# A change to a kernel

A Trainium2 kernel in raw Bass. Each change is traced through the code before it is run; then its result is given, and at the end why.

## The inputs

From the reference program:

~~~python
kernel_name = 'mk_gnn_ffn_d1_gnn_r8_6b59af'
~~~

The reference program's inputs, by name, type and shape:

~~~text
x: float32 [1250, 512]
src: int32 [20000]
dst: int32 [20000]
L0_gnn_Wq: float32 [512, 2048]
L0_gnn_bq: float32 [2048]
L0_gnn_Wk: float32 [512, 2048]
L0_gnn_bk: float32 [2048]
L0_gnn_Wv: float32 [512, 2048]
L0_gnn_bv: float32 [2048]
L0_gnn_Wskip: float32 [512, 2048]
L0_gnn_bskip: float32 [2048]
L0_gnn_Wlin: float32 [2048, 512]
L0_gnn_blin: float32 [512]
L0_gnn_gamma: float32 [512]
L0_gnn_beta: float32 [512]
L0_ffn_and_w1: float32 [160, 160]
L0_ffn_and_b1: float32 [160]
L0_ffn_and_w2: float32 [160, 160]
L0_ffn_and_b2: float32 [160]
L0_ffn_or_w1: float32 [160, 160]
L0_ffn_or_b1: float32 [160]
L0_ffn_or_w2: float32 [160, 160]
L0_ffn_or_b2: float32 [160]
L0_ffn_xor_w1: float32 [160, 160]
L0_ffn_xor_b1: float32 [160]
L0_ffn_xor_w2: float32 [160, 160]
L0_ffn_xor_b2: float32 [160]
~~~

## The kernel

This version passes the check below. Parts that the changes do not touch are left out, as marked.

~~~python
from contextlib import ExitStack
import numpy as np
import concourse.bass as bass
from concourse import mybir
F32 = mybir.dt.float32
F32R = mybir.dt.float32r
BF16 = mybir.dt.bfloat16
F16 = mybir.dt.float16
I32 = mybir.dt.int32
U16 = mybir.dt.uint16
U8 = mybir.dt.uint8
ALU = mybir.AluOpType
ACT = mybir.ActivationFunctionType
AX_X = mybir.AxisListType.X
N = 1250
E = 20000
D = 512
H = 4
P = 128
R = 125
NT = N // R
ET = E // R
KC = D // P
GT = 2
GC = GT * R
NG = NT // GT
RESULTS = 3
RING = 6
MARGIN = 2
SCALE = 1.0 / float(np.sqrt(D))
MASKED = 1.0e30
EPS = 1e-5
BANK = 512
HID = 160
FEAT = 6
ROUND = 12582912.0
LO_HI_OUT = 80
G_PROD, M_PROD, K_PROD = range(3)
LAST_G = 3 * (H - 1)
COLS = [(0, 512), (512, 512), (1024, N - 1024)]
PLANES = 3
NP = -(-N // PLANES)
PT_GROUPS = [(0, 4), (4, 4), (8, 2)]
def window(d):
    share = ET // NT
    return range(max(0, share * d - MARGIN), min(ET, share * (d + 1) + MARGIN))
def part(d, i):
    w = window(d)
    return w[len(w) * i // KC:len(w) * (i + 1) // KC]
def operands(p):
    h, kind = divmod(p, 3)
    return [5 * h + 2 * kind + i for i in range(2 if kind < K_PROD else 1)]
def graph_layer(nc, x, src, dst, weights, bias_cols, blin, gamma, beta, mlp_w1, mlp_w2, mlp_b2, out):
    mats = nc.dram_tensor("products", [2 * H, P, 2, KC, D], F32).ap()
    with ExitStack() as ctx:
        at = [(nc.sbuf_base + 63) // 64 * 64]
        sizes = {F32: 4, F32R: 4, I32: 4, BF16: 2, F16: 2, U16: 2}
        def put(name, shape, dt):
            t = nc.alloc_sbuf_tensor_at(name, shape, dt, offset=at[0])
            at[0] += (int(np.prod(shape[1:])) * sizes[dt] + 31) // 32 * 32
            return t
        def sem(name):
            return ctx.enter_context(nc.semaphore(name))
        xT = [put(f"xT_{s}", [P, KC, N], F32R) for s in ("hi", "lo")]
        count = put("count", [P, NT, PLANES * NP + 1], U16)
        acc = put("acc", [P, NT, D], F32)
# ... lines 67 to 100 left out
        prod = [prod_parts[:, s] for s in range(2)]
        onehot_src = [put(f"onehot_src{i}", [P, N if i == 0 else NP + 1], BF16) for i in range(RING)]
        onehot_dst = [put(f"onehot_dst{i}", [P, R], BF16) for i in range(RING)]
        node_id = put("node_id", [P, N], F16)
# ... lines 105 to 122 left out
        tail_at = at[0]
        mbuf = put("mbuf", [P, 2, KC, D], F32R)
        gbuf = put("gbuf", [P, 2, KC, D], F32R)
        tT = [put(f"tT{i}", [P, 2, KC, GC], F32R) for i in range(2)]
# ... lines 127 to 146 left out
        ps_s = ctx.enter_context(nc.psum_tensor("ps_s", [P, 3 * BANK], F32))
        ps_t = ctx.enter_context(nc.psum_tensor("ps_t", [P, 2, BANK], F32))
        ps_o = ctx.enter_context(nc.psum_tensor("ps_o", [P, BANK], F32))
        ps_r = ctx.enter_context(nc.psum_tensor("ps_r", [P, 2, BANK], F32))
        wbank = [ps_t[:, 0, :], ps_t[:, 1, :], ps_o[:, :], ps_r[:, 0, :]]
        ps_brow = ps_r[0:4, 1, :]
        ps_uv = ps_s[0:2 * H, BANK:3 * BANK].rearrange("p (a n) -> p a n", a=2)
        ps_uvT = [ps_s[:, BANK * (1 + a):BANK * (1 + a) + KC * 2 * H] for a in range(2)]
        ps_bcast = [ps_s[0:R, 2 * BANK:3 * BANK], ps_r[0:R, 1, :]]
        ps_cd = ps_s[0:R, 0:NT * 2 * H].rearrange("p (t s h) -> p t h s", s=2, h=H)
        ps_cc = ps_s[0:R, NT * 2 * H:NT * 2 * H + H]
# ... lines 158 to 183 left out
        count_final = sem("count_final")
        rot_done, rot_hi, rot_free = sem("rot_done"), sem("rot_hi"), sem("rot_free")
        scores_done, mask_ready, top_ready, shift_ready, nbias_ready, exp_done, prob_ready, zcl_ready = (
            sem("scores_done"), sem("mask_ready"), sem("top_ready"), sem("shift_ready"),
            sem("nbias_ready"), sem("exp_done"), sem("prob_ready"), sem("zcl_ready"))
        zinv_ready = sem("zinv_ready")
        pt_done, pt_hi, pt_free = sem("pt_done"), sem("pt_hi"), sem("pt_free")
        out_ps, acc_ready = sem("out_ps"), sem("acc_ready")
        tail_step = sem("tail_step")
        h_var, h_rstd, h_norm, h_res = sem("h_var"), sem("h_rstd"), sem("h_norm"), sem("h_res")
        z_var, z_rstd, z_norm = sem("z_var"), sem("z_rstd"), sem("z_norm")
        feat_ready, featT_ready, z_final, o_ready = (sem("feat_ready"), sem("featT_ready"), sem("z_final"),
                                                     sem("o_ready"))
        block = ctx.enter_context(nc.Block())
        def last_use(n):
            h, m = divmod(n, 5)
            return 3 * h + (0, 0, 1, 2, 2)[m]
        fill = {}
        for last in (False, True):
            c = NT
            for k in range(NT + 6):
                if last and 0 <= k - 5 < NT:
                    fill[last, "hid", k - 5] = c
                    c += 2
                if k % 2 and k < NT - 1:
                    fill[last, "t", k] = c
                    c += 2
                if last and 0 <= k - 4 < NT:
                    fill[last, "feat", k - 4] = c
                    c += 1
        def side_fills(last, k):
            if k % 2 and k < NT - 1:
                return [(fill[last, "t", k] + half, k // 2 + 1, half) for half in range(2)]
            if not last and k in (NT, NT + 1):
                return [(8 + k, 0, k - NT)]
            return []
        def g0_row(h):
            return g0[:, bass.ds(h, 1), :].rearrange("p h k -> p (h k)")
        def g0_col(h, c):
            return g0[:, bass.ds(h, 1), c]
        def cd_col(h, d):
            return cd[0:R, d, bass.ds(h, 1)]
        def rot(h, local):
            return 2 + 20 * h + local
        @block.sync
        def _(sp):
            sp.dma_start(edge_i[0:R, 0, :], src).then_inc(edges_in, 16)
            sp.dma_start(edge_i[0:R, 1, :], dst).then_inc(edges_in, 16)
            for n in range(5 * H):
                if n >= 2:
                    sp.wait_ge(split_ready[n % 2], n // 2)
                sp.dma_start(stage[n % 2][:], weights[n % 5][n // 5]).then_inc(stage_in[n % 2], 16)
                if n == 1:
                    sp.dma_start(bcol[:], bias_cols).then_inc(bias_in, 16)
                    sp.dma_start(acc[0:R, :, :], x.rearrange("(t p) n -> p t n", p=R)).then_inc(x_in, 16)
                    sp.dma_start(srow_bc[0:R, :], blin.partition_broadcast(R)).then_inc(bias_in, 16)
            sp.wait_ge(prod_done, 12 * H)
            for i in range(KC):
                sp.wait_ge(prod_out[i], 32 * H)
            sp.dma_start(gbuf[:].bitcast(F32), mats[0]).then_inc(g_in, 16)
            sp.dma_start(mbuf[:].bitcast(F32), mats[1]).then_inc(m_in, 16)
            with sp.Fori(0, H - 1) as h:
                sp.wait_ge(rot_done, rot(h, 10))
                sp.dma_start(mbuf[:].bitcast(F32), mats[bass.ds(2 * h + 3, 1)][0]).then_inc(m_in, 16)
                sp.wait_ge(rot_done, rot(h, 18))
                sp.dma_start(gbuf[:].bitcast(F32), mats[bass.ds(2 * h + 2, 1)][0]).then_inc(g_in, 16)
            sp.wait_ge(rot_done, rot(H - 1, 10))
            sp.dma_start(gamma_bc[0:R, :], gamma.partition_broadcast(R)).then_inc(tail_in, 16)
            sp.dma_start(beta_bc[0:R, :], beta.partition_broadcast(R)).then_inc(tail_in, 16)
            sp.dma_start(w2_bc[0:R, :], mlp_w2.partition_broadcast(R)).then_inc(tail_in, 16)
            sp.dma_start(b2_bc[0:R, :], mlp_b2.partition_broadcast(R)).then_inc(tail_in, 16)
            for i in range(3):
                sp.dma_start(w1_raw[FEAT * i:FEAT * i + FEAT, :], mlp_w1).then_inc(tail_in, 16)
            for t in range(NT + 4):
                if t < NT:
                    if t >= 1:
                        sp.wait_ge(h_res, t)
                    sp.dma_start(xres[0:R, :], x[R * t:R * t + R, :]).then_inc(xres_in, 16)
                if t >= 4:
                    done = t - 4
                    sp.wait_ge(o_ready, done + 1)
                    sp.dma_start(out[R * done:R * done + R, :],
                                 acc[0:R, done, :]).then_inc(out_done, 16)
            sp.wait_ge(out_done, 16 * NT)
        @block.gpsimd
        def _(pool):
# ... lines 270 to 277 left out
            pool.wait_ge(pool_step, 6)
            nc.gpsimd.affine_select(out=ident[:], in_=ident[:], compare_op=ALU.not_equal, fill=1.0, base=0,
                                    pattern=[[-1, P]], channel_multiplier=1).then_inc(consts_ready, 1)
            nc.gpsimd.iota(bits_w[0:R, :], [[0, 4], [-1, 16]], base=16, channel_multiplier=0,
                           allow_small_or_imprecise_dtypes=True).then_inc(consts_ready, 1)
            nc.gpsimd.iota(nib_id[0:R, :], [[1, 16]], base=int(ROUND), channel_multiplier=0,
                           allow_small_or_imprecise_dtypes=True).then_inc(consts_ready, 1)
            nc.gpsimd.affine_select(out=sel[:, 0, :], in_=sel[:, 0, :], compare_op=ALU.is_ge, fill=1.0,
                                    base=-2, pattern=[[0, R]], channel_multiplier=1).then_inc(consts_ready, 1)
            nc.gpsimd.affine_select(out=sel[:, 1, :], in_=sel[:, 1, :], compare_op=ALU.is_ge, fill=1.0,
                                    base=1, pattern=[[0, R]], channel_multiplier=-1).then_inc(consts_ready, 1)
            def store_product(p, i):
                pool.wait_ge(prod_free, 4 * p + i + 1)
                pool.dma_start(mats[2 * (p // 3) + p % 3, :, :, i],
                               prod_parts[:, :, i, :].bitcast(F32)).then_inc(prod_out[i], 16)
            def split_lo(p):
                for n in operands(p):
                    if n % 2:
                        pool.wait_ge(hi_ready[1], n // 2 + 1)
                        nc.gpsimd.tensor_tensor(opnd[n % 4][1][:], stage[1][:], opnd[n % 4][0][:].bitcast(F32),
                                                ALU.subtract).then_inc(split_ready[1], 1)
            steps = [6]
            def link(ins):
                steps[0] += 1
                ins.then_inc(pool_step, 1)
                pool.wait_ge(pool_step, steps[0])
            def factors(t, ready):
                link(nc.gpsimd.tensor_scalar(veps[0:R, t], mv[0:R, t, 1], EPS, None, ALU.add))
                link(nc.gpsimd.tensor_tensor(rstd[0:R, t], veps[0:R, t], eps_pow[0:R, t], ALU.pow))
                link(nc.gpsimd.tensor_tensor(nmr[0:R, t], mv[0:R, t, 0], rstd[0:R, t], ALU.mult))
                nc.gpsimd.tensor_scalar(nmr[0:R, t], nmr[0:R, t], -1.0, None, ALU.mult).then_inc(ready, 1)
# ... lines 309 to 320 left out
            for base, way in ((-FEAT, 1), (2 * FEAT - 1, -1)):
                link(nc.gpsimd.affine_select(out=row_mask[:, 0:1], in_=row_mask[:, 0:1], compare_op=ALU.is_ge,
                                             fill=0.0, base=base, pattern=[[0, 1]], channel_multiplier=way))
            nc.gpsimd.tensor_scalar(row_mask[:, 1:2], row_mask[:, 0:1], -1.0, 1.0, ALU.mult,
                                    ALU.add).then_inc(rows_marked, 1)
# ... lines 326 to 345 left out
        def _(act):
            def split_hi(p, odd):
                for n in operands(p):
                    if n % 2 == odd:
                        act.wait_ge(stage_in[odd], 16 * (n // 2 + 1))
                        if n >= 4:
                            act.wait_ge(prod_done, 4 * last_use(n - 4) + 4)
                        nc.scalar.activation(opnd[n % 4][0][:], stage[odd][:], ACT.Copy).then_inc(hi_ready[odd], 1)
            def save_counts(d):
                act.wait_ge(onehot_used, sum(len(window(t)) for t in range(d + 1)))
                if d:
                    act.wait_ge(count_saved, (PLANES + 1) * d)
                nc.scalar.activation(packed[0:R, 0:NP], ps_s[0:R, 0:NP], ACT.Copy).then_inc(packed_ready, 1)
                act.wait_ge(packed_ready, d + 1)
                planes = packed[0:R, 0:NP].bitcast(U8).rearrange("p (n b) -> p b n", b=4)
                for b in range(PLANES + 1):
                    to = count[0:R, d, NP * b:NP * b + NP] if b < PLANES else onehot_src[0][0:R, NP + 1:2 * NP + 1]
                    nc.scalar.activation(to, planes[:, b, :], ACT.Copy,
                                         accum_out=planesum[0:R, d, b:b + 1]).then_inc(count_saved, 1)
            act.wait_ge(consts_ready, 1)
            nc.scalar.activation(ident_r[:], ident[:], ACT.Copy).then_inc(consts_ready, 1)
            def save_product_hi(p, i):
                h, kind = divmod(p, 3)
                if kind == K_PROD:
                    if h == H - 1:
                        act.wait_ge(prod_free, 4 * p + i + 1)
                        act.wait_ge(prod_out[i], 32 * H)
                        nc.scalar.activation(prod[0][:, i, :], acc[:, i, :], ACT.Copy).then_inc(prod_hi, 1)
                    return
                act.wait_ge(prod_done, 4 * p + i + 1)
                if p:
                    act.wait_ge(prod_out[i], 16 * (2 * h + kind))
                nc.scalar.activation(prod[0][:, i, :], wbank[i], ACT.Copy).then_inc(prod_hi, 1)
            split_hi(0, 0)
            split_hi(0, 1)
            save_counts(0)
            for p in range(3 * H):
                for i in range(KC):
                    save_product_hi(p, i)
                    if i < 2 and p + 1 < 3 * H:
                        split_hi(p + 1, 1 - i)
                    if p == 1:
                        act.wait_ge(ln_rstd, 1)
                        for t in range(NT * i // KC, NT * (i + 1) // KC):
                            nc.scalar.activation(acc[0:R, t, :], acc[0:R, t, :], ACT.Identity,
                                                 scale=rstd[0:R, t:t + 1],
                                                 bias=nmr[0:R, t:t + 1]).then_inc(xn_ready, 1)
                if p + 1 < NT:
                    save_counts(p + 1)
                if p == 1:
                    for t in range(NT):
                        act.wait_ge(xt_done, t + 1)
                        nc.scalar.activation(xT[0][:, :, R * t:R * t + R],
                                             wbank[t % 4][:, 0:KC * R].rearrange("p (k r) -> p k r", k=KC),
                                             ACT.Copy).then_inc(xt_hi, 1)
            def mask(d):
                nc.scalar.activation(maskb[0:R, :], count[0:R, d, 0:N], ACT.Relu, scale=-MASKED,
                                     bias=big[0:R, 0:1]).then_inc(mask_ready, 1)
            def rotating_hi(h, local, kind, a):
                r = rot(h, local)
                act.wait_ge(rot_done, r + 1)
                if kind == "y":
                    nc.scalar.activation(y[0:R, 0, a, :], ps_r[0:R, local % 2, :], ACT.Copy).then_inc(rot_hi, 1)
                    return
                g, half = a
                for j in range(2):
                    c = 2 * half + j
                    ins = nc.scalar.activation(tT[g % 2][:, 0, c, :], ps_r[:, local % 2, GC * j:GC * j + GC],
                                               ACT.Identity, bias=g0_now[:, c:c + 1])
                ins.then_inc(rot_hi, 1)
            def pt_high(h, d, groups):
                for j in groups:
                    a, w = PT_GROUPS[j]
                    m = 3 * (NT * h + d) + j
                    act.wait_ge(pt_done, m + 1)
                    nc.scalar.activation(pT[d % 2][0:R, 0, a:a + w, :],
                                         ps_t[0:R, (3 * d + j) % 2, 0:w * R].rearrange("p (k r) -> p k r", k=w),
                                         ACT.Copy).then_inc(pt_hi, 1)
            def tail(k):
                if 0 <= k - 2 < NT:
                    t = k - 2
                    act.wait_ge(h_rstd, t + 1)
                    normed(acc[0:R, t, :], t, h_norm)
            def tail_result(k):
                if 0 <= k - 4 < NT:
                    t = k - 4
                    act.wait_ge(z_rstd, t + 1)
                    if t >= RESULTS:
                        act.wait_ge(o_ready, t - RESULTS + 1)
                    normed(xz[t % RESULTS][0:R, :], t, z_norm)
            def normed(dst, t, ready):
                nc.scalar.activation(dst, acc[0:R, t, :], ACT.Identity, scale=rstd[0:R, t:t + 1],
                                     bias=nmr[0:R, t:t + 1]).then_inc(ready, 1)
            def take_g0(h):
                nc.scalar.activation(g0_now[:], g0_row(h), ACT.Copy).then_inc(g0_taken, 1)
                act.wait_ge(g0_taken, h + 1)
            act.wait_ge(g0_ready, 1)
            take_g0(0)
            for half in range(2):
                rotating_hi(0, half - 2, "t", (0, half))
            act.wait_ge(count_final, 1)
            mask(0)
            def head(h, last):
                for t in range(NT):
                    rotating_hi(h, t, "y", t)
                for d in range(NT + 4 if last else NT + 2):
                    n = NT * h + d
                    if last:
                        tail_result(d)
                    if 0 <= d - 2 < NT:
                        pt_high(h, d - 2, [2])
                    if d < NT:
                        act.wait_ge(nbias_ready, n + 1)
                        nc.scalar.activation(prob[d % 2][0:R, :], prob[d % 2][0:R, :], ACT.Exp, scale=SCALE,
                                             bias=nbias[0:R, d:d + 1]).then_inc(exp_done, 1)
                        if not (last and d == NT - 1):
                            act.wait_ge(top_ready, n + 2)
                            mask((d + 1) % NT)
                    if not last and d == NT:
                        take_g0(h + 1)
                    for local, g, half in side_fills(last, d):
                        rotating_hi(h, local, "t", (g, half))
                    if 0 <= d - 1 < NT:
                        pt_high(h, d - 1, [0, 1])
                    if last:
                        tail(d)
            with act.Fori(0, H - 1) as h:
                head(h, False)
            head(H - 1, True)
        @block.vector
        def _(dve):
            steps = [0]
            def link(ins):
                steps[0] += 1
                ins.then_inc(dve_step, 1)
                dve.wait_ge(dve_step, steps[0])
            def split_lo(p):
                for n in operands(p):
                    if n % 2 == 0:
                        dve.wait_ge(hi_ready[0], n // 2 + 1)
                        nc.vector.tensor_tensor(opnd[n % 4][1][:], stage[0][:], opnd[n % 4][0][:].bitcast(F32),
                                                ALU.subtract).then_inc(split_ready[0], 1)
            made = [0]
            def onehots(d, some):
                for t in some:
                    i = made[0]
                    if i >= RING:
                        dve.wait_ge(onehot_used, i - RING + 1)
                    nc.vector.tensor_scalar(onehot_src[i % RING][0:R, 0:NP], node_id[0:R, 0:NP],
                                            edge_p[0:R, 0, t:t + 1], edge_p[0:R, 1, t:t + 1],
                                            ALU.is_equal, ALU.mult)
                    nc.vector.tensor_scalar(onehot_dst[i % RING][0:R, :], node_id[0:R, R * d:R * d + R],
                                            edge_f[0:R, 1, t:t + 1], None, ALU.is_equal).then_inc(onehot_ready, 1)
                    made[0] += 1
            def skip_lo(i):
                dve.wait_ge(prod_hi, 8 * H + i + 1)
                nc.vector.tensor_tensor(prod[1][:, i, :], acc[:, i, :], prod[0][:, i, :].bitcast(F32),
                                        ALU.subtract).then_inc(ksplit_ready, 1)
            def save_product(p, some):
                h, kind = divmod(p, 3)
                for i in some:
                    dve.wait_ge(prod_done, 4 * p + i + 1)
                    if kind == K_PROD:
                        a = acc[:, i, :]
                        if h == 0:
                            ins = nc.vector.tensor_copy(a, wbank[i])
                        else:
                            ins = nc.vector.tensor_tensor(a, wbank[i], a, ALU.add)
                        ins.then_inc(prod_free, 1)
                        continue
                    dve.wait_ge(prod_hi, 4 * (2 * h + kind) + i + 1)
                    ins = nc.vector.tensor_tensor(prod[1][:, i, :], wbank[i], prod[0][:, i, :].bitcast(F32),
                                                  ALU.subtract)
# ... lines 519 to 538 left out
            for b in range(4):
                if b < 2:
# ... lines 541 to 543 left out
                    both = bcol[:, b, :].rearrange("p (h k) -> p h k", h=H)
                else:
                    hi, lo, both = bpart[:, :, 2 * b - 4], bpart[:, :, 2 * b - 3], bcol[:, b, :]
                link(nc.vector.tensor_copy(hi, both))
# ... lines 548 to 551 left out
            for p in range(3 * H):
# ... lines 553 to 594 left out
                if p == 1:
                    for t in range(NT):
                        dve.wait_ge(xt_hi, t + 1)
                        nc.vector.tensor_tensor(xT[1][:, :, R * t:R * t + R],
                                                wbank[t % 4][:, 0:KC * R].rearrange("p (k r) -> p k r", k=KC),
                                                xT[0][:, :, R * t:R * t + R].bitcast(F32),
                                                ALU.subtract).then_inc(xt_free, 1)
            dve.wait_ge(cd_done, 1)
# ... lines 603 to 625 left out
                    def rows_again(t):
                        nc.vector.tensor_scalar(onehot_src[0][0:R, :], node_id[0:R, :],
                                                edge_f[0:R, 0, bass.ds(t, 1)], None, ALU.is_equal)
                        nc.vector.tensor_scalar(onehot_dst[0][0:R, :], node_id[0:R, R * d:R * d + R],
                                                edge_f[0:R, 1, bass.ds(t, 1)], None,
                                                ALU.is_equal).then_inc(again_ready, 1)
# ... lines 632 to 634 left out
                        rows_again(t)
                    dve.wait_ge(again_used, ET * (d + 1))
                    nc.vector.tensor_reduce(rowsum[0:R, d:d + 1], ps_s[0:R, 0:N], AX_X, ALU.add)
                    nc.vector.tensor_copy(count[0:R, d, 0:N], ps_s[0:R, 0:N]).then_inc(again_saved, 1)
                dve.wait_ge(again_saved, NT)
            nc.vector.tensor_scalar(has[0:R, :], rowsum[0:R, :], 0.0, None, ALU.is_gt).then_inc(count_final, 1)
            dve.wait_ge(bcast_saved, 2)
            dve.wait_ge(count_final, 1)
            for t in range(NT):
                dve.wait_ge(skip_done, t + 1)
                bank = ps_o[0:R, :] if t % 2 == 0 else ps_r[0:R, 0, :]
                nc.vector.scalar_tensor_tensor(out=acc[0:R, t, :], in0=vrow_bc[0:R, :], scalar=has[0:R, t:t + 1],
                                               in1=bank, op0=ALU.mult, op1=ALU.add).then_inc(skip_free, 1)
                dve.wait_ge(skip_free, t + 1)
                nc.vector.tensor_tensor(acc[0:R, t, :], acc[0:R, t, :], srow_bc[0:R, :],
                                        ALU.add).then_inc(acc_ready, 1)
            def rotating_lo(h, local, kind, a, last=False):
                highs = local if kind == "y" or not last else NT + 2 * (a[0] - 1) + a[1]
                dve.wait_ge(rot_hi, rot(h, highs) + 1)
                if kind == "y":
                    nc.vector.tensor_tensor(y[0:R, 1, a, :], ps_r[0:R, local % 2, :],
                                            y[0:R, 0, a, :].bitcast(F32), ALU.subtract).then_inc(rot_free, 1)
                    return
                g, half, head = a
                for j in range(2):
                    c = 2 * half + j
                    ins = nc.vector.scalar_tensor_tensor(
                        out=tT[g % 2][:, 1, c, :], in0=ps_r[:, local % 2, GC * j:GC * j + GC],
                        scalar=g0_col(head, c), in1=tT[g % 2][:, 0, c, :].bitcast(F32),
                        op0=ALU.add, op1=ALU.subtract)
                ins.then_inc(rot_free, 1)
            def pt_low(h, d, groups):
                for j in groups:
                    a, w = PT_GROUPS[j]
                    m = 3 * (NT * h + d) + j
                    dve.wait_ge(pt_hi, m + 1)
                    nc.vector.tensor_tensor(pT[d % 2][0:R, 1, a:a + w, :],
                                            ps_t[0:R, (3 * d + j) % 2, 0:w * R].rearrange("p (k r) -> p k r", k=w),
                                            pT[d % 2][0:R, 0, a:a + w, :].bitcast(F32),
                                            ALU.subtract).then_inc(pt_free, 1)
            def add_out(h, d):
                n = NT * h + d
                dve.wait_ge(out_ps, n + 1)
                dve.wait_ge(zinv_ready, n + 1)
                nc.vector.scalar_tensor_tensor(out=acc[0:R, d, :], in0=ps_o[0:R, :], scalar=zinv[0:R, d:d + 1],
                                               in1=acc[0:R, d, :], op0=ALU.mult, op1=ALU.add).then_inc(acc_ready, 1)
            tails = [0]
            def chain(ins):
                tails[0] += 1
                ins.then_inc(tail_step, 1)
                dve.wait_ge(tail_step, tails[0])
            def moments(t, src, ready):
                chain(nc.vector.bn_stats(stats[0:R, t, :], src))
                nc.vector.bn_aggr(mv[0:R, t, :], stats[0:R, t, :]).then_inc(ready, 1)
# ... lines 689 to 699 left out
            s_gate = [small[0:R, 98 + i:99 + i] for i in range(2)]
            def split_w1():
                dve.wait_ge(tail_in, 7 * 16)
                dve.wait_ge(rows_marked, 1)
                chain(nc.vector.tensor_copy(w1_parts[:], w1_raw))
                chain(nc.vector.tensor_tensor(w1_raw, w1_raw, w1_parts[:].bitcast(F32), ALU.subtract))
                chain(nc.vector.tensor_scalar(w1_parts[:], w1_parts[:].bitcast(F32), row_mask[:, 1:2], None, ALU.mult))
                nc.vector.scalar_tensor_tensor(out=w1_parts[:], in0=w1_raw, scalar=row_mask[:, 0:1],
                                               in1=w1_parts[:].bitcast(F32), op0=ALU.mult,
                                               op1=ALU.add).then_inc(w1_ready, 1)
# ... lines 710 to 740 left out
            def feat_copy(t):
                local = fill[True, "feat", t]
                dve.wait_ge(rot_done, rot(H - 1, local) + 1)
                nc.vector.tensor_copy(featT[:], ps_r[0:3 * FEAT, local % 2, 0:2 * R].rearrange(
                    "p (r n) -> p r n", r=2)).then_inc(rot_free, 1)
            def results(t):
                z = xz[t % RESULTS]
                local = fill[True, "hid", t]
                for r in range(2):
                    dve.wait_ge(rot_done, rot(H - 1, local + r) + 1)
                    hid = ps_r[0:R, (local + r) % 2, 0:3 * HID]
                    for o in range(3):
                        h_o = hid[:, HID * o:HID * o + HID]
                        ins = nc.vector.scalar_tensor_tensor(out=h_o, in0=h_o, scalar=0.0,
                                                             in1=w2_bc[0:R, HID * o:HID * o + HID], op0=ALU.max,
                                                             op1=ALU.mult, accum_out=s_y[:, r, o:o + 1])
                    ins.then_inc(rot_free, 1)
                dve.wait_ge(rot_free, rot(H - 1, local + 1) + 1)
                chain(nc.vector.tensor_tensor(s_y, s_y, b2_bc[0:R, :].unsqueeze(1).broadcast_to([R, 2, 3]),
                                              ALU.add))
# ... lines 761 to 765 left out
                    ins = nc.vector.tensor_scalar(s_one[:, r, :], nib_id[0:R, :], s_sel[:, r:r + 1],
                                                  s_gate[t % 2], ALU.is_equal, ALU.mult)
                chain(ins)
                o = z[0:R, LO_HI_OUT:LO_HI_OUT + 32]
                nc.vector.tensor_tensor(o, o, hot, ALU.add).then_inc(z_final, 1)
            def tail(k):
                if 0 <= k - 4 < NT:
                    feat_copy(k - 4)
                if 0 <= k - 2 < NT:
                    dve.wait_ge(acc_ready, NT * H + k - 1)
                    moments(k - 2, acc[0:R, k - 2, :], h_var)
                if 0 <= k - 3 < NT:
                    dve.wait_ge(h_res, k - 2)
                    moments(k - 3, acc[0:R, k - 3, :], z_var)
            for half in range(2):
                rotating_lo(0, half - 2, "t", (0, half, 0))
            def head(h, last):
                for t in range(NT):
                    rotating_lo(h, t, "y", t, last)
                if last:
                    split_w1()
                for d in range(NT + 6 if last else NT + 2):
                    n = NT * h + d
                    if 0 <= d - 2 < NT:
                        pt_low(h, d - 2, [2])
                    if last and 0 <= d - 5 < NT:
                        results(d - 5)
                    if last and 0 <= d - 4 < NT:
                        features(d - 4)
                    if d < NT:
                        dve.wait_ge(scores_done, n + 1)
                        dve.wait_ge(mask_ready, n + 1)
                        nc.vector.memset(total[:], 0.0)
                        nc.vector.tensor_tensor_reduce(prob[d % 2][0:R, :], ps_s[0:R, 0:N], maskb[0:R, :], 1.0,
                                                       -0.1 * MASKED, ALU.subtract, ALU.max,
                                                       top[0:R, d:d + 1]).then_inc(top_ready, 1)
                        dve.wait_ge(top_ready, n + 2)
                        nc.vector.tensor_tensor(shift[0:R, d:d + 1], top[0:R, d:d + 1], cd_col(h, d),
                                                ALU.add).then_inc(shift_ready, 1)
                        dve.wait_ge(shift_ready, n + 1)
                        nc.vector.tensor_scalar(nbias[0:R, d:d + 1], cd_col(h, d), shift[0:R, d:d + 1],
                                                SCALE, ALU.subtract, ALU.mult).then_inc(nbias_ready, 1)
                    for local, g, half in side_fills(last, d):
                        rotating_lo(h, local, "t", (g, half, h if g else h + 1), last)
                    if d < NT:
                        dve.wait_ge(exp_done, n + 1)
                        nc.vector.tensor_tensor_reduce(prob[d % 2][0:R, :], prob[d % 2][0:R, :],
                                                       count[0:R, d, 0:N], 1.0, 0.0, ALU.mult, ALU.add,
                                                       zsum[0:R, d:d + 1]).then_inc(prob_ready, 1)
                        dve.wait_ge(prob_ready, n + 1)
                        nc.vector.tensor_scalar(zcl[0:R, d:d + 1], zsum[0:R, d:d + 1], 1.0e-30, None,
                                                ALU.max).then_inc(zcl_ready, 1)
                        dve.wait_ge(zcl_ready, n + 1)
                        nc.vector.reciprocal(zinv[0:R, d:d + 1], zcl[0:R, d:d + 1]).then_inc(zinv_ready, 1)
                    if 2 <= d < NT + 2:
                        add_out(h, d - 2)
                    if 0 <= d - 1 < NT:
                        pt_low(h, d - 1, [0, 1])
                    if last:
                        tail(d)
            with dve.Fori(0, H - 1) as h:
                head(h, False)
            head(H - 1, True)
        @block.tensor
        def _(pe):
            def mm3(out_, a, b, start, stop):
                nc.tensor.matmul(out_, a[0], b[0], start=start, stop=False)
                nc.tensor.matmul(out_, a[0], b[1], start=False, stop=False)
                return nc.tensor.matmul(out_, a[1], b[0], start=False, stop=stop)
            def product(p):
                h, kind = divmod(p, 3)
                for n in operands(p):
                    pe.wait_ge(split_ready[n % 2], n // 2 + 1)
                left = opnd[(5 * h + (0, 2, 4)[kind]) % 4]
                right = opnd[(5 * h + (1, 3, 3)[kind]) % 4]
                for i in range(KC):
                    if p:
                        pe.wait_ge(prod_free, 4 * (p - 1) + i + 1)
# ... lines 844 to 847 left out
                    for k in range(KC):
                        if h == 0 and kind != G_PROD and k == KC - 1:
                            for kk in range(KC):
                                for s in range(2):
                                    nc.tensor.matmul(o[:, P * kk:P * kk + P], left[s][:, kk, cols], ident_r[:],
                                                     start=False, stop=False)
                        ins = mm3(o, [left[s][:, k, cols] for s in range(2)], [right[s][:, k, :] for s in range(2)],
                                  k == 0, k == KC - 1)
                    ins.then_inc(prod_done, 1)
                    if i == 0 and kind == G_PROD:
                        uv_parts(h, left, right)
                    if i == 0 and kind == K_PROD:
                        bias_rows(h, right)
                    if p + 1 < NT:
# ... lines 862 to 864 left out
            def uv_parts(h, wq, wk):
                if h == 0:
                    pe.wait_ge(bias_parts, 1)
                for a, (w, b) in enumerate(((wq, 1), (wk, 0))):
                    for k in range(KC):
                        at = 2 * H * (KC * h + k)
                        for s in range(2):
                            ins = nc.tensor.matmul(ps_uv[:, a, :], bpad[:, b, at:at + 2 * H], w[s][:, k, :],
                                                   start=(h == 0 and k == 0 and s == 0),
                                                   stop=(h == H - 1 and k == KC - 1 and s == 1))
                if h == H - 1:
                    ins.then_inc(uv_done, 1)
            def bias_rows(h, wlin):
                for k in range(KC):
                    w = bpart[:, KC * h + k, :]
                    nc.tensor.matmul(ps_brow, w, wlin[0][:, k, :], start=(h == 0 and k == 0), stop=False)
                    if h == 0:
                        nc.tensor.matmul(ps_brow[:, P * k:P * k + P], w, ident_r[:], start=False, stop=False)
                    ins = nc.tensor.matmul(ps_brow, w, wlin[1][:, k, :], start=False,
                                           stop=(h == H - 1 and k == KC - 1))
                if h == H - 1:
                    ins.then_inc(brow_done, 1)
            def cd_by_rows():
                pe.wait_ge(g0_ready, 1)
                for c, w in COLS:
                    for k in range(KC):
                        for s in range(2):
                            ins = nc.tensor.matmul(ps_s[0:2 * H, c:c + w],
                                                   u_parts[:, k, :, :].rearrange("p s h -> p (s h)"),
                                                   xT[s][:, k, c:c + w], start=(k == 0 and s == 0),
                                                   stop=(k == KC - 1 and s == 1))
                ins.then_inc(cd_rows_done, 1)
            used = [0]
            def count_part(d, i):
                if d and i == 0:
                    pe.wait_ge(packed_ready, d)
                for t in part(d, i):
                    n = used[0]
                    pe.wait_ge(onehot_ready, n + 1)
                    nc.tensor.matmul(ps_s[0:R, 0:NP], onehot_dst[n % RING][0:R, :], onehot_src[n % RING][0:R, 0:NP],
                                     start=(t == window(d)[0]),
                                     stop=(t == window(d)[-1])).then_inc(onehot_used, 1)
                    used[0] += 1
# ... lines 908 to 910 left out
            for p in range(3 * H):
# ... lines 912 to 919 left out
                if p == 1:
                    for t in range(NT):
                        if t < 4:
                            pe.wait_ge(prod_free, 4 + t + 1)
                        else:
                            pe.wait_ge(xt_free, t - 3)
                        pe.wait_ge(xn_ready, t + 1)
# ... lines 927 to 941 left out
            def skip_tile(t):
                if t >= 2:
                    pe.wait_ge(skip_free, t - 1)
                o = ps_o[0:R, :] if t % 2 == 0 else ps_r[0:R, 0, :]
                for k in range(KC):
                    ins = mm3(o, [xT[s][:, k, R * t:R * t + R] for s in range(2)], [prod[s][:, k, :] for s in range(2)],
                              k == 0, k == KC - 1)
                ins.then_inc(skip_done, 1)
# ... lines 950 to 955 left out
            with pe.If(missed > 0):
                pe.wait_ge(bcast_saved, 2)
                for d in range(NT):
                    if d:
                        pe.wait_ge(again_saved, d)
                    def step(t, start, stop):
                        pe.wait_ge(again_ready, ET * d + t + 1)
                        for c, w in COLS:
                            ins = nc.tensor.matmul(ps_s[0:R, c:c + w], onehot_dst[0][0:R, :],
                                                   onehot_src[0][0:R, c:c + w], start=start, stop=stop)
                        ins.then_inc(again_used, 1)
                    step(0, True, False)
                    with pe.Fori(1, ET - 1) as t:
                        step(t, False, False)
                    step(ET - 1, False, True)
            for t in range(2, NT):
                skip_tile(t)
            def score_side(h, local, half, g, first=False):
                r = rot(h, local)
                if not first:
                    pe.wait_ge(rot_free, r - 1)
                for j in range(2):
                    c = 2 * half + j
                    for k in range(KC):
                        ins = mm3(ps_r[:, local % 2, GC * j:GC * j + GC],
                                  [gbuf[:, s, k, P * c:P * c + P] for s in range(2)],
                                  [xT[s][:, k, GC * g:GC * g + GC] for s in range(2)], k == 0, k == KC - 1)
                ins.then_inc(rot_done, 1)
            def scores(h, d, cols, last):
                n = NT * h + d
                if cols[0] == 0:
                    pe.wait_ge(top_ready, n + 1)
                    if d % 2 == 0:
                        pe.wait_ge(rot_free, rot(h, (fill[last, "t", d - 1] if d else -2) + 2))
                g = d // GT
                for c, w in [COLS[i] for i in cols]:
                    for k in range(KC):
                        ins = mm3(ps_s[0:R, c:c + w],
                                  [tT[g % 2][:, s, k, R * (d % 2):R * (d % 2) + R] for s in range(2)],
                                  [xT[s][:, k, c:c + w] for s in range(2)], k == 0, k == KC - 1)
                if cols[-1] == len(COLS) - 1:
                    ins.then_inc(scores_done, 1)
            def transposes(h, d, groups):
                n = NT * h + d
                pe.wait_ge(prob_ready, n + 1)
                for j in groups:
                    a, w = PT_GROUPS[j]
                    pe.wait_ge(pt_free, 3 * n + (2 if j == 2 else 1))
                    for k in range(w):
                        ins = nc.tensor.transpose(ps_t[0:R, (3 * d + j) % 2, R * k:R * k + R],
                                                  prob[d % 2][0:R, R * (a + k):R * (a + k) + R], ident[0:R, 0:R])
                    ins.then_inc(pt_done, 1)
            def outputs(h, d):
                n = NT * h + d
                pe.wait_ge(pt_free, 3 * n + 3)
                pe.wait_ge(acc_ready, NT + n)
                if d == 0:
                    pe.wait_ge(rot_free, rot(h, NT))
                for t in range(NT):
                    if t == PT_GROUPS[2][0]:
                        pe.wait_ge(pt_free, 3 * n + 4)
                    ins = mm3(ps_o[0:R, :], [pT[d % 2][0:R, s, t, :] for s in range(2)],
                              [y[0:R, s, t, :] for s in range(2)], t == 0, t == NT - 1)
                ins.then_inc(out_ps, 1)
            pe.wait_ge(g_in, 16)
            pe.wait_ge(skip_free, NT)
            pe.wait_ge(brow_saved, 1)
            for half in range(2):
                score_side(0, half - 2, half, 0, first=True)
            pe.wait_ge(bcast_saved, 2)
            pe.wait_ge(cd_ready, 1)
            pe.wait_ge(count_final, 1)
            def head(h, last):
                pe.wait_ge(m_in, 16 * (h + 1))
                for t in range(NT):
                    r = rot(h, t)
                    pe.wait_ge(rot_free, r - 1)
                    for k in range(KC):
                        ins = mm3(ps_r[0:R, t % 2, :], [xT[s][:, k, R * t:R * t + R] for s in range(2)],
                                  [mbuf[:, s, k, :] for s in range(2)], k == 0, k == KC - 1)
                    ins.then_inc(rot_done, 1)
                for d in range(NT + 6 if last else NT + 2):
                    if d < NT:
                        scores(h, d, [0], last)
                    if not last and d == NT + 1:
                        score_side(h, 19, 1, 0)
                    if 0 <= d - 2 < NT:
                        transposes(h, d - 2, [2])
                    if last and 0 <= d - 5 < NT:
                        t = d - 5
                        for r in range(2):
                            local = fill[True, "hid", t] + r
                            pe.wait_ge(rot_free, rot(h, local) - 1)
                            if r == 0:
                                pe.wait_ge(w1_ready, 1)
                                pe.wait_ge(rot_free, rot(h, fill[True, "feat", t]) + 1)
                            nc.tensor.matmul(ps_r[0:R, local % 2, 0:3 * HID], featT[:, r, :], w1_parts[:],
                                             start=True, stop=True).then_inc(rot_done, 1)
                    if d < NT:
                        scores(h, d, [1, 2], last)
                    if d != NT + 1:
                        for local, g, half in side_fills(last, d):
                            if g == 0:
                                pe.wait_ge(g_in, 16 * (h + 2))
                            score_side(h, local, half, g)
                    if 2 <= d < NT + 2:
                        outputs(h, d - 2)
                    if 0 <= d - 1 < NT:
                        transposes(h, d - 1, [0, 1])
                    if last and 0 <= d - 4 < NT:
                        t = d - 4
                        local = fill[True, "feat", t]
                        pe.wait_ge(rot_free, rot(h, local) - 1)
                        pe.wait_ge(feat_ready, t + 1)
                        for r in range(2):
                            ins = nc.tensor.transpose(ps_r[0:3 * FEAT, local % 2, R * r:R * r + R],
                                                      feat3[0:R, r, :].bitcast(F32),
                                                      ident[0:R, 0:R])
                        ins.then_inc(rot_done, 1)
            with pe.Fori(0, H - 1) as h:
                head(h, False)
            head(H - 1, True)
_INS = ["x", "src", "dst", "Wq", "Wk", "Wv", "Wlin", "Wskip", "biases", "blin", "gamma", "beta", "mlp_w1",
        "mlp_w2", "mlp_b2"]
def kernel(**inputs):
    import concourse.bacc as _bacc
    from concourse.bass_utils import run_bass_kernel_spmd as _run
    def g(name):
        return np.ascontiguousarray(inputs[name])
    def rows_first(w):
        return np.ascontiguousarray(w.reshape(H, KC, P, D).transpose(0, 2, 1, 3))
    ops = ("and", "or", "xor")
    w1 = [g(f"L0_ffn_{o}_w1") for o in ops]
    feats = [np.concatenate([w1[i][r] for i in range(3)]) for r in (0, 1, 44, 45, 46)]
# ... lines 1090 to 1107 left out
    }
    nc = _bacc.Bacc("TRN2", target_bir_lowering=False, num_devices=1)
    ap = {n: nc.dram_tensor(f"in_{n}", a.shape, mybir.dt.from_np(a.dtype), kind="ExternalInput").ap()
          for n, a in arrays.items()}
    out = nc.dram_tensor("out_0", (N, D), F32, kind="ExternalOutput").ap()
# ... lines 1113 to 1117 left out
~~~

## The check

Each version is built for the chip and then run in the instruction-level simulator with its race detector on. The run must end, and the outputs must be finite and agree with the reference within bounds. A version can fail by a data race, a semaphore race, a deadlock, NaN or inf, wrong values, a read of memory that it has not written, or a refusal by the build. The simulator fills memory that was never written with NaN and refuses most reads of bytes that still belong to an earlier tile. The race detector takes semaphore waits and drains, with what follows from them, as order. Queue order serves between TensorE's matmuls and transposes, except in the row-tile case below; on another engine it does not order a compute instruction's write after an earlier compute instruction's read, whatever the distance. It also counts as data races, when nothing orders them, two engines on one PSUM bank and 32-partition quadrant, reads included; two matmuls from different row tiles of one tiling mode into one bank and quadrant; and two Pool instructions in which different Q7 cores both read or both write the same 16 partitions, the cores being counted from each operand's start partition. A wait on an engine's compute instruction covers its earlier compute instructions. Most reads of SBUF or PSUM bytes last written under another tensor's name are refused, padding included.

## Change 1, to the kernel above

~~~diff
--- before.py
+++ after.py
@@ -200,7 +200,9 @@
             return 3 * h + (0, 0, 1, 2, 2)[m]
         fill = {}
         for last in (False, True):
-            c = NT
+            for t in range(NT - 2):
+                fill[last, "y", t] = t
+            c = NT - 2
             for k in range(NT + 6):
                 if last and 0 <= k - 5 < NT:
                     fill[last, "hid", k - 5] = c
@@ -208,9 +210,13 @@
                 if k % 2 and k < NT - 1:
                     fill[last, "t", k] = c
                     c += 2
+                if k < 2:
+                    fill[last, "y", NT - 2 + k] = c
+                    c += 1
                 if last and 0 <= k - 4 < NT:
                     fill[last, "feat", k - 4] = c
                     c += 1
+        LAST_Y = fill[False, "y", NT - 1]
         def side_fills(last, k):
             if k % 2 and k < NT - 1:
                 return [(fill[last, "t", k] + half, k // 2 + 1, half) for half in range(2)]
@@ -243,11 +249,11 @@
             sp.dma_start(gbuf[:].bitcast(F32), mats[0]).then_inc(g_in, 16)
             sp.dma_start(mbuf[:].bitcast(F32), mats[1]).then_inc(m_in, 16)
             with sp.Fori(0, H - 1) as h:
-                sp.wait_ge(rot_done, rot(h, 10))
+                sp.wait_ge(rot_done, rot(h, LAST_Y + 1))
                 sp.dma_start(mbuf[:].bitcast(F32), mats[bass.ds(2 * h + 3, 1)][0]).then_inc(m_in, 16)
                 sp.wait_ge(rot_done, rot(h, 18))
                 sp.dma_start(gbuf[:].bitcast(F32), mats[bass.ds(2 * h + 2, 1)][0]).then_inc(g_in, 16)
-            sp.wait_ge(rot_done, rot(H - 1, 10))
+            sp.wait_ge(rot_done, rot(H - 1, LAST_Y + 1))
             sp.dma_start(gamma_bc[0:R, :], gamma.partition_broadcast(R)).then_inc(tail_in, 16)
             sp.dma_start(beta_bc[0:R, :], beta.partition_broadcast(R)).then_inc(tail_in, 16)
             sp.dma_start(w2_bc[0:R, :], mlp_w2.partition_broadcast(R)).then_inc(tail_in, 16)
@@ -390,14 +396,14 @@
                             nc.scalar.activation(acc[0:R, t, :], acc[0:R, t, :], ACT.Identity,
                                                  scale=rstd[0:R, t:t + 1],
                                                  bias=nmr[0:R, t:t + 1]).then_inc(xn_ready, 1)
-                if p + 1 < NT:
-                    save_counts(p + 1)
                 if p == 1:
                     for t in range(NT):
                         act.wait_ge(xt_done, t + 1)
                         nc.scalar.activation(xT[0][:, :, R * t:R * t + R],
                                              wbank[t % 4][:, 0:KC * R].rearrange("p (k r) -> p k r", k=KC),
                                              ACT.Copy).then_inc(xt_hi, 1)
+                if p + 1 < NT:
+                    save_counts(p + 1)
             def mask(d):
                 nc.scalar.activation(maskb[0:R, :], count[0:R, d, 0:N], ACT.Relu, scale=-MASKED,
                                      bias=big[0:R, 0:1]).then_inc(mask_ready, 1)
@@ -446,7 +452,7 @@
             act.wait_ge(count_final, 1)
             mask(0)
             def head(h, last):
-                for t in range(NT):
+                for t in range(NT - 2):
                     rotating_hi(h, t, "y", t)
                 for d in range(NT + 4 if last else NT + 2):
                     n = NT * h + d
@@ -465,6 +471,8 @@
                         take_g0(h + 1)
                     for local, g, half in side_fills(last, d):
                         rotating_hi(h, local, "t", (g, half))
+                    if d < 2:
+                        rotating_hi(h, fill[last, "y", NT - 2 + d], "y", NT - 2 + d)
                     if 0 <= d - 1 < NT:
                         pt_high(h, d - 1, [0, 1])
                     if last:
@@ -649,7 +657,7 @@
                 nc.vector.tensor_tensor(acc[0:R, t, :], acc[0:R, t, :], srow_bc[0:R, :],
                                         ALU.add).then_inc(acc_ready, 1)
             def rotating_lo(h, local, kind, a, last=False):
-                highs = local if kind == "y" or not last else NT + 2 * (a[0] - 1) + a[1]
+                highs = local if local < LAST_Y or not last or kind == "y" else NT + 2 * (a[0] - 1) + a[1]
                 dve.wait_ge(rot_hi, rot(h, highs) + 1)
                 if kind == "y":
                     nc.vector.tensor_tensor(y[0:R, 1, a, :], ps_r[0:R, local % 2, :],
@@ -780,10 +788,8 @@
             for half in range(2):
                 rotating_lo(0, half - 2, "t", (0, half, 0))
             def head(h, last):
-                for t in range(NT):
+                for t in range(NT - 2):
                     rotating_lo(h, t, "y", t, last)
-                if last:
-                    split_w1()
                 for d in range(NT + 6 if last else NT + 2):
                     n = NT * h + d
                     if 0 <= d - 2 < NT:
@@ -817,12 +823,16 @@
                                                 ALU.max).then_inc(zcl_ready, 1)
                         dve.wait_ge(zcl_ready, n + 1)
                         nc.vector.reciprocal(zinv[0:R, d:d + 1], zcl[0:R, d:d + 1]).then_inc(zinv_ready, 1)
+                    if d < 2:
+                        rotating_lo(h, fill[last, "y", NT - 2 + d], "y", NT - 2 + d, last)
                     if 2 <= d < NT + 2:
                         add_out(h, d - 2)
                     if 0 <= d - 1 < NT:
                         pt_low(h, d - 1, [0, 1])
                     if last:
                         tail(d)
+                        if d == 2:
+                            split_w1()
             with dve.Fori(0, H - 1) as h:
                 head(h, False)
             head(H - 1, True)
@@ -981,6 +991,12 @@
                                   [gbuf[:, s, k, P * c:P * c + P] for s in range(2)],
                                   [xT[s][:, k, GC * g:GC * g + GC] for s in range(2)], k == 0, k == KC - 1)
                 ins.then_inc(rot_done, 1)
+            def values(h, local, t):
+                pe.wait_ge(rot_free, rot(h, local) - 1)
+                for k in range(KC):
+                    ins = mm3(ps_r[0:R, local % 2, :], [xT[s][:, k, R * t:R * t + R] for s in range(2)],
+                              [mbuf[:, s, k, :] for s in range(2)], k == 0, k == KC - 1)
+                ins.then_inc(rot_done, 1)
             def scores(h, d, cols, last):
                 n = NT * h + d
                 if cols[0] == 0:
@@ -1010,7 +1026,7 @@
                 pe.wait_ge(pt_free, 3 * n + 3)
                 pe.wait_ge(acc_ready, NT + n)
                 if d == 0:
-                    pe.wait_ge(rot_free, rot(h, NT))
+                    pe.wait_ge(rot_free, rot(h, LAST_Y + 1))
                 for t in range(NT):
                     if t == PT_GROUPS[2][0]:
                         pe.wait_ge(pt_free, 3 * n + 4)
@@ -1027,13 +1043,8 @@
             pe.wait_ge(count_final, 1)
             def head(h, last):
                 pe.wait_ge(m_in, 16 * (h + 1))
-                for t in range(NT):
-                    r = rot(h, t)
-                    pe.wait_ge(rot_free, r - 1)
-                    for k in range(KC):
-                        ins = mm3(ps_r[0:R, t % 2, :], [xT[s][:, k, R * t:R * t + R] for s in range(2)],
-                                  [mbuf[:, s, k, :] for s in range(2)], k == 0, k == KC - 1)
-                    ins.then_inc(rot_done, 1)
+                for t in range(NT - 2):
+                    values(h, t, t)
                 for d in range(NT + 6 if last else NT + 2):
                     if d < NT:
                         scores(h, d, [0], last)
@@ -1058,6 +1069,8 @@
                             if g == 0:
                                 pe.wait_ge(g_in, 16 * (h + 2))
                             score_side(h, local, half, g)
+                    if d < 2:
+                        values(h, fill[last, "y", NT - 2 + d], NT - 2 + d)
                     if 2 <= d < NT + 2:
                         outputs(h, d - 2)
                     if 0 <= d - 1 < NT:
~~~

### Trace

1. The hunks, in order.
   - `fill`: adds "y" entries, starts `c` at `NT - 2`, and defines `LAST_Y`.
   - SP: the two `rot_done` waits before `mbuf` is overwritten become `rot(h, LAST_Y + 1)`.
   - ACT setup: `save_counts(p + 1)` moves below the xT copy loop at p == 1 (ps_s bank 0, `packed`, `count`, wbank).
   - ACT head: 8 y tiles in front, and two inside d = 0, 1 after the side fills.
   - DVE: `highs` gets a new rule, two y tiles move into d = 0, 1, and `split_w1` moves to the end of d == 2.
   - PE: new `values`, used 8 times in front and in d = 0, 1; `outputs` at d == 0 waits `rot(h, LAST_Y + 1)`.

2. The numbering, run by hand. y0..y7 are 0..7, so c = 8.
   - k = 0: even, no t; y8 = 8, c = 9.
   - k = 1: t = 9, 10; y9 = 11, c = 12.
   - k = 3: t = 12, 13. For not-last: k = 5 gives 14, 15 and k = 7 gives 16, 17. The literal `8 + k` gives 18, 19 at k = 10, 11. That makes 20 per head, matching `rot`'s stride.
   - Last head: k = 4 gives feat0 = 14; k = 5 gives hid0 = 15, 16, t = 17, 18 and feat1 = 19. From k = 2 on, c equals its old value of 12. `LAST_Y` = 11 in both variants.

3. Do the three engines take the locals in the same order? PE issues 0..7; at d = 0, `values` with 8; at d = 1, `score_side` 9, 10 and then `values` 11. ACT runs `side_fills` and then the `if d < 2` y tile: 8, 9, 10, 11. DVE runs side fills, the exp part, then y: the same order. Each counter's nth increment therefore belongs to local n on all three, up to local 11.

4. Is a ps_r bank overwritten early? `values` waits `rot_free >= rot(h, local) - 1`.
   - h = 0, local 8: rot is 10, so the wait is 9, which is locals -2..6 released. Local 6 is the last user of bank 0.
   - Local 9: `score_side` waits 10, so local 7 is released from bank 1.
   - Local 11: waits 12, so local 9 is released.
   - Local 12 waits 13, so local 10 is released.

   ACT reads a bank only after its `rot_done`, and DVE only after `rot_hi`, or after `rot_done` alone for feat and hid. PE fills the other bank meanwhile, so one bank never has two engines in it.

5. `highs` in the last head, where feat and hid raise `rot_done` but not `rot_hi`.
   - y8: 8. t with g = 1: locals 9, 10 are below 11, so highs = local; the highs already issued number 9 and 10 within the head. y9: 11.
   - g = 2: 10 + 2 + half = 12, 13, with 12 highs before it. g = 3 (locals 17, 18): 14, 15. These are exactly the positions in ACT's order. The old formula would have given 10, 11 for g = 1, so the new clause is needed and right.

6. Can d = 0 or d = 1 deadlock?
   - d = 0: PE does scores and then `values` 8, which needs DVE's front tiles. DVE needs `exp_done`; ACT gives it after `nbias_ready`, does mask(1) after `top_ready`, then the high of 8. DVE's low of 8 follows.
   - d = 1: PE `score_side` 10 waits for local 8 to be freed, which DVE did at the end of d = 0. `values` 11 waits for local 9, which DVE frees before it waits for exp. PE issues 11 before `transposes(h, 0, [0, 1])`, whose results ACT and DVE take only after y9.
   - d = 2: `scores` waits `rot(h, 11)`, locals 0..10; then `outputs` waits `rot(h, 12)`, local 11 included. DVE frees 11 in d = 1. No cycle appears.

7. Is `y` ready and free? The `outputs` wait covers the lows of y8 and y9, and those follow the highs through `rot_hi`. In the next head, ACT writes `y` only after a `rot_done` that PE raises behind the previous `outputs`; a wait on a PE instruction covers its earlier ones. DVE's low waits on ACT.

8. `mbuf`: its last reader is local 11. SP waits `rot_done >= 2 + 20h + 12`, which is met by local 11's increment. The gbuf reload still waits for 18, so the g sides up to 17 are done. In head h + 1 PE waits `m_in`.

9. `split_w1`. It waits `tail_in` 112; SP issues those loads only after local 11 of the last head. At its old place in front of the loop it would have stood before DVE freed y8, a deadlock; hence the move. At d == 2 local 11 is already behind DVE, so the loads can be issued. Its consumer on PE is hid0 at d = 5 through `w1_ready`. `w2_bc` and `b2_bc` are used in `results`, from d = 5 on, behind the wait. `tails` counts in program order, so the `chain` values stay exact.

10. Does something lose cover from the removed early `tail_in` wait? `tail(2)` now runs `moments(0)` and raises `h_var` before that wait. `moments` itself reads only `acc`, after `acc_ready` 41. If Pool read `gamma_bc` relying only on DVE's old wait, it would be exposed. Those Pool lines are left out, so nothing printed shows such a read.
   `stats`, even if it shared bytes with `mbuf`, is written after `acc_ready`, hence after `out_ps`, behind local 11 on PE.

11. `save_counts` at p == 1 means `save_counts(2)`. Could PE's xT loop need `packed_ready` 3? PE waits `packed_ready` d only in `count_part(d, 0)`. The wait for d = 3 belongs to product 2 if the calls follow `p + 1`, as the printed guard `if p + 1 < NT` suggests; the call itself is left out. The xT loop waits `prod_free`, `xt_free` and `xn_ready`, all served without `save_counts(2)`. `xn_ready` is raised inside ACT's i loop, ahead of both blocks.
   The transposes use ps_t, ps_o and ps_r; ps_s bank 0 keeps its counts until ACT reads them, since `count_part(3, 0)` waits for `packed_ready` 3. `onehot_src[0]`'s plane part starts at column 418, past the 417 columns that `onehots` writes. The `count_saved` sequence is unchanged.

12. Legality: `values` uses the old operands and shapes, [125, 512] fp32 in one bank, and the 12 matmuls start and stop as before. No space is added. `tT[1]` for g = 1 is written after `rot_done` 9, behind all earlier scores on PE.

13. Weighing: every printed count agrees. The riskiest new accesses are the late y tiles, closed by `pe.wait_ge(rot_free, rot(h, LAST_Y + 1))`, and the `mbuf` overwrite, closed by SP's `rot(h, LAST_Y + 1)`. What remains is the unseen Pool use of the tail constants. The forecast is a pass.

Verdict before the run: it passes the check (chance of passing: 85 in 100).

### Result

The version passed the check.

## Why change 1 passed

A near version deadlocked:

~~~text
DeadlockException: Deadlock detected!
simulate(): machine quiescent with 57 timeline(s) still parked — deadlock:
  core 0 I-1266: parked on SemWait { wait: SyncWait { sync_type: semaphore, id: 168, ant_name: Some("nbias_ready"), wait_mode: sem_ge_imm, wait_value: Some(31), wait_reg: None }, receive_overhead_ns: 8 }
  core 0 I-228: parked on SemWait { wait: SyncWait { sync_type: semaphore, id: 161, ant_name: Some("rot_done"), wait_mode: sem_ge_imm, wait_value: Some(74), wait_reg: None }, receive_overhead_ns: 0 }
[cut]
~~~

From that version to this one:

~~~diff
--- before.py
+++ after.py
@@ -791,6 +791,4 @@
                 for t in range(NT - 2):
                     rotating_lo(h, t, "y", t, last)
-                if last:
-                    split_w1()
                 for d in range(NT + 6 if last else NT + 2):
                     n = NT * h + d
@@ -834,4 +832,6 @@
                     if last:
                         tail(d)
+                        if d == 2:
+                            split_w1()
             with dve.Fori(0, H - 1) as h:
                 head(h, False)
~~~

The riskiest place is the last head, where `split_w1` waits for loads that now depend on a y tile inside the d loop. SP issues the seven `tail_in` loads only after `sp.wait_ge(rot_done, rot(H - 1, LAST_Y + 1))`, that is 2 + 60 + 12 = 74, the increment of local 11. PE raises it at d = 1, behind `scores` for n = 31, which waits `top_ready` 32. Only DVE raises that, in the last head's d = 0 trip.

The near version kept `split_w1()` in front of that loop, so DVE stopped at `dve.wait_ge(tail_in, 7 * 16)`. The message shows the two other sides: one wait for `rot_done` 74, SP's, and one for `nbias_ready` 31, ACT's wait for DVE at n = 30. DVE's and PE's own parked waits are not in the printed part; their place in the cycle follows from the code.

In this version `if d == 2: split_w1()` comes after DVE has done d = 0 and freed local 11 in d = 1, so SP can pass. The first use, PE's hid matmul at d = 5, still waits `w1_ready`. Before the change all ten y tiles preceded the loop and SP waited `rot(H - 1, 10)`, so the early call was safe. The deciding rule, that a wait must not precede work its own signal needs, comes from the code; the message confirms it.

On a chip. No chip run of this version is shown, and a pass in the simulator leaves that open.

The trace in hindsight. The forecast was right. Step 9 decided it: it named the old place of `split_w1` as a deadlock, the near version's failure. One claim of step 5 is false. Step 5 says "the new clause is needed". The old formula gives 10 and 11 for locals 9 and 10, one high later each, and both waits can be met: ACT's high 10 does not need DVE's low of 9, and PE's local 11 needs only local 9 freed, which DVE does before it waits for high 11. The old rule would have waited longer, not hung (not run). The other recounted numbers hold. Steps 10 and 11 rested partly on left-out lines, the Pool tail reads and the calls of `count_part`; for both, the pass settles the simulator's verdict.

To carry over. When work moves from in front of a loop into it, and a DMA is gated on that work, check every wait on that DMA's semaphore: an engine must not reach it before it has done its own share of the work that the DMA's gate needs.
